# A change to a kernel

A Trainium2 kernel in raw Bass. Each change is traced through the code before it is run; then its result is given, and at the end why.

## The inputs

From the reference program:

~~~python
kernel_name = 'mk_xattn_ffn_d2_seqx_r8_ad4d0c'
~~~

The reference program's inputs, by name, type and shape:

~~~text
x: float32 [2, 512, 128]
ctx_1024: float32 [2, 77, 128]
mask_BxS2_bk0: bool [2, 77]
L0_xattn_Wq: float32 [128, 128]
L0_xattn_Wk: float32 [128, 128]
L0_xattn_Wv: float32 [128, 128]
L0_xattn_Wo: float32 [128, 128]
L0_ffn_W1: float32 [8, 512, 128]
L0_ffn_W2: float32 [8, 128, 512]
L0_ffn_Wr: float32 [8, 128]
L1_xattn_rms_scale: float32 [128]
L1_xattn_q_w: float32 [4, 128, 32]
L1_xattn_kv_w: float32 [2, 1, 128, 32]
L1_xattn_out_w: float32 [4, 32, 128]
L1_ffn_W: float32 [128, 128]
L1_ffn_Wp: float32 [32, 128]
L1_ffn_bp: float32 [32]
L1_ffn_sim: float32 [32, 4]
L1_ffn_temp: float32 [1]
L1_ffn_Wd0: float32 [1, 128]
L1_ffn_Wu0: float32 [128, 1]
L1_ffn_Wd1: float32 [2, 128]
L1_ffn_Wu1: float32 [128, 2]
L1_ffn_Wd2: float32 [4, 128]
L1_ffn_Wu2: float32 [128, 4]
L1_ffn_Wd3: float32 [8, 128]
L1_ffn_Wu3: float32 [128, 8]
~~~

## The kernel

This version passes the check below. Parts that the changes do not touch are left out, as marked.

~~~python
import concourse.bass as bass
from concourse import mybir
from contextlib import ExitStack
P = 128
B, S, D = 2, 512, 128
NT = S // P
TILES = B * NT
NQ, TQ = 4, 2
NG = 5
FIRST, COUNT, SLOT = (0, 2, 4, 6, 7), (2, 2, 2, 1, 1), (0, 0, 0, 0, 1)
SQ = TQ * P
KC = 77
KCP = 80
H0, HD0 = 16, 8
GH = 4
G0 = H0 // GH
VS = GH * HD0
NB, BK = 3, 103
KB = (0, 103, 205)
H1, HD1 = 4, 32
E, F = 8, 512
FC = F // P
E1 = 4
RANKS = [1, 2, 4, 8]
RMAX = max(RANKS)
RSUM = E1 * RMAX
PROJ = 32
LAG = 4
NH = 6
NST = 4
NY = 3
PAIRS = FC // 2
UQ = E * PAIRS
UNITS = NQ * UQ
NEVER = -(2.0 ** 100)
CLAMP = 4.605170185988091
EULER = 2.718281828459045
def columns(*widths):
    out, at = {}, 0
    for name, n in widths:
        out[name] = slice(at, at + n)
        at += n
    return out, at
# ... lines 44 to 49 left out
def fused_layers(nc, x, ctx_nat, ctx_t, ctx_4, mask, c0, w0, c1, w1, up_w, down_w, out):
# ... lines 51 to 53 left out
    ALU = mybir.AluOpType
    ACT = mybir.ActivationFunctionType
    AX = mybir.AxisListType
    UH = NB * 2
    with ExitStack() as ctx:
        def sb(name, shape, dt=fp32):
            return ctx.enter_context(nc.sbuf_tensor(name, shape, dt))
        def sem(name):
            return ctx.enter_context(nc.semaphore(name))
        def sems(name, n=B):
            return [sem(f"{name}{k}") for k in range(n)]
        PS = ctx.enter_context(nc.psum_tensor("PS", [P, 8, 512], fp32))
# ... lines 66 to 69 left out
        X = sb("X", [P, TILES, D])
        Z = sb("Z", [P, TILES, D])
        stats = sb("stats", [P, TILES, 6]); mv = sb("mv", [P, TILES, 2])
        rstd = sb("rstd", [P, TILES]); ve = sb("ve", [P, TILES]); mhalf = sb("mhalf", [P, TILES]); one = sb("one", [P, 1])
        ZT = sb("ZT", [P, B * S])
# ... lines 75 to 110 left out
        stats0_ok = sems("stats0_ok"); rstd0_ok = sems("rstd0_ok"); z0_ok = sems("z0_ok"); zt0_ps = sems("zt0_ps"); zt0_ok = sems("zt0_ok")
        stats_ok = sems("stats_ok", NG); rstd_ok = sems("rstd_ok", NG); z_ok = sems("z_ok", NQ); zt_ps = sems("zt_ps", NG); zt_ok = sems("zt_ok", NG); x_ok = sems("x_ok", NQ); x1_ok = sems("x1_ok", NG)
        warm_ok = sem("warm_ok"); consts = sem("consts"); idr_ok = sem("idr_ok"); kones = sem("kones")
        k_ps = sem("k_ps"); k_hi = sem("k_hi"); k2_ok = sem("k2_ok"); k_ok = sems("k_ok"); v_ps = sem("v_ps"); v_ok = sem("v_ok")
# ... lines 115 to 117 left out
        ont_ok = sem("ont_ok"); proj_ps = sem("proj_ps")
        w_hi = sem("w_hi"); w_up = sem("w_up"); z_hi = sems("z_hi", NQ); zsplit_ok = sems("zsplit_ok", NQ)
        lg_ps = sem("lg_ps"); lg_read = sem("lg_read"); margin = sem("margin"); gw_ok = sem("gw_ok")
        h_ps = sem("h_ps"); silu_ok = sem("silu_ok"); down_ok = sem("down_ok"); y_used = sem("y_used")
# ... lines 122 to 133 left out
        QBANK = ((1, 2, 3, 4), (1, 2, 3, 1))
# ... lines 135 to 137 left out
        QK = (7, 7, 7, 1, 4)
# ... lines 139 to 142 left out
        PD = (5, 5, 5, 1, 4)
        GD = (5, 5, 5, 6, 2)
        LAST = (5, 5, 5, 0, 3)
        UP = (5, 5, 5, 6, 5)
        ROUTES = (slice(0, 2), slice(2, 4), slice(4, 8))
        def quarter(q):
            return slice(q * TQ, (q + 1) * TQ)
        def group(g):
            return slice(FIRST[g], FIRST[g] + COUNT[g])
        def span_of(layer, g):
            return quarter(g) if layer == 1 else group(g)
        def group_columns(g):
            return slice(FIRST[g] * P, (FIRST[g] + COUNT[g]) * P)
        def slot(g, t=None):
            if t is None:
                return slice(SLOT[g] * P, (SLOT[g] + COUNT[g]) * P)
            return slice((SLOT[g] + t) * P, (SLOT[g] + t + 1) * P)
        def turn_of(layer, g):
            return layer - (g == NQ)
        def hidden_rows(u):
            k = u - (NQ - 1) * UQ
            if k < 0 or k >= 12:
                return H[:, u % NH, :]
            if k < 8:
                return flat[:, 7 * SQ + k * S:7 * SQ + (k + 1) * S]
            return Wst[:, k - 8, :]
        def columns_of(q):
            return slice(q * SQ, (q + 1) * SQ)
        def tiles(b):
            return slice(b * NT, (b + 1) * NT)
        def tokens(b):
            return slice(b * S, (b + 1) * S)
# ... lines 175 to 177 left out
            def part(cols):
                return w0[:, cols]
# ... lines 180 to 202 left out
            def link(ins, count=[0]):
                count[0] += 1
                ins.then_inc(pool_step, 1)
                pool.wait_ge(pool_step, count[0])
            def inverse_root_first(b):
                pool.wait_ge(stats0_ok[b], 1)
                nc.gpsimd.tensor_tensor(rstd[:, tiles(b)], ve[:, tiles(b)], mhalf[:, tiles(b)], ALU.pow).then_inc(rstd0_ok[b], 1)
                pool.wait_ge(rstd0_ok[b], 1)
            def inverse_root(layer, q):
                ts = span_of(layer, q)
                pool.wait_ge(stats_ok[q], turn_of(layer, q))
                nc.gpsimd.tensor_tensor(rstd[:, ts], ve[:, ts], mhalf[:, ts], ALU.pow).then_inc(rstd_ok[q], 1)
                pool.wait_ge(rstd_ok[q], turn_of(layer, q))
            def split_weights(e):
                k = e % NST
                pool.wait_ge(ld_up[k], 16 * (e // NST + 1))
                nc.gpsimd.tensor_tensor(W1hi[:, e, :], Wst[:, k, :], one[:, :].broadcast_to([P, F]), ALU.mult).then_inc(w_hi, 1)
                pool.wait_ge(w_hi, e + 1)
                nc.gpsimd.tensor_tensor(W1lo[:, e, :], Wst[:, k, :], W1hi[:, e, :].bitcast(fp32), ALU.subtract).then_inc(w_up, 1)
                pool.wait_ge(w_up, e + 1)
            def proj_norms(q):
                pool.wait_ge(pss_ok, q + 1)
                nc.gpsimd.tensor_tensor(rn[:, group(q)], ss[:, group(q)], mhalf[:, group(q)], ALU.pow).then_inc(prn_ok, 1)
                pool.wait_ge(prn_ok, q + 1)
            def low_rank_power(q):
                pool.wait_ge(d_ok, q + 1)
                nc.gpsimd.tensor_tensor(ex[:, quarter(q), :], euler[:, :, :], ex[:, quarter(q), :], ALU.pow).then_inc(ex_ok, 1)
                pool.wait_ge(ex_ok, q + 1)
# ... lines 231 to 298 left out
        def _(act):
# ... lines 300 to 303 left out
            def copy(to, source):
                return nc.scalar.activation(to, source, ACT.Copy)
            def zt_first(b):
                act.wait_ge(zt0_ps[b], 1)
                copy(ZT[:, tokens(b)], PS[:, 0, :]).then_inc(zt0_ok[b], 1)
            def q_high(b, g):
                act.wait_ge(q_ps[b], g + 1)
                copy(Qaug[0:96, b, g, :], PS[0:96, QBANK[b][g], :]).then_inc(q_hi[b], 1)
                if b:
                    copy(H[32:64, g, :], PS[32:64, QBANK[b][g], :]).then_inc(q_raw, 1)
            def k_high(n):
                act.wait_ge(k_ps, n + 1)
                copy(K2[:, 2 * n:2 * n + 2, :, :].rearrange("p g b k -> p (g b k)"), PS[0:96, 6 + n, 0:2 * B * KC]).then_inc(k_hi, 1)
            def m_rows(b):
                act.wait_ge(m_ps, b + 1)
                for g in (0, 2):
                    copy(Qaug[96:P, b, g, :], PS[32 * g:32 * g + 32, 4, :]).then_inc(m_even, 1)
            def exps(b, u):
                n = UH * b + u
                act.wait_ge(sc_ps, n + 1)
                if b:
                    act.wait_ge(pv_ok, u // 2 + 1)
                bank = 2 * (n % 2)
                nc.scalar.activation(PT[:, u, :, :], PS[0:BK, bank:bank + 2, :], ACT.Exp,
                                     scale=float(HD0) ** -0.5).then_inc(exp_ok, 1)
            def z_split(q):
                act.wait_ge(zt_ps[q], 1)
                copy(Zhi[:, columns_of(q)], PS[:, TURN1[q], 0:SQ]).then_inc(z_hi[q], 1)
                copy(ZT[:, columns_of(q)], PS[:, TURN1[q], 0:SQ]).then_inc(zt_ok[q], 1)
            def key_ones(b):
                act.wait_ge(ld_c0, 16)
                copy(Kaug[96:P, b, :, :], C0s[96:P, C0["ones"]].unsqueeze(1).broadcast_to([32, G0, GH * KC])).then_inc(kones, 1)
            k_high(0)
            k_high(1)
            zt_first(0)
            for g in range(G0):
                q_high(0, g)
            key_ones(0)
            zt_first(1)
            for g in range(G0):
                q_high(1, g)
            m_rows(0)
            for u in range(UH):
                exps(0, u)
            key_ones(1)
            act.wait_ge(t_min, 1)
            nc.scalar.activation(tscale[:, :], tscale[:, :], ACT.Exp).then_inc(t_exp, 1)
            m_rows(1)
            for u in range(UH):
                exps(1, u)
            z_split(0)
            nc.scalar.preload_act_table(ACT.Silu)
            def hidden(u):
                act.wait_ge(h_ps, u + 1)
                if u >= NH:
                    act.wait_ge(down_ok, u - NH + 1)
                nc.scalar.activation(hidden_rows(u), PS[:, u % 2, :], ACT.Silu).then_inc(silu_ok, 1)
            def half_tanh(n):
                act.wait_ge(margin, n + 1)
                nc.scalar.activation(gw[:, 0, ROUTES[n]], gw[:, 0, ROUTES[n]], ACT.Tanh, scale=0.5).then_inc(gw_ok, 1)
            def zt_copy(layer, q):
                act.wait_ge(zt_ps[q], turn_of(layer, q))
                copy(ZT[:, group_columns(q)], PS[:, (TURN2, TURN3)[layer - 2][q], slot(q)]).then_inc(zt_ok[q], 1)
            def q1_high(q):
                act.wait_ge(q1_rot, q + 1)
                copy(Q1hi[:, group_columns(q)], Qr[:, 0, slot(q)]).then_inc(q1_hi, 1)
            def exp1(q):
                act.wait_ge(rstd_ok[q], turn_of(2, q))
                for t in range(COUNT[q]):
                    k, row = FIRST[q] + t, Pn1[:, SLOT[q] + t, :]
                    act.wait_ge(sub1_ok, k + 1)
                    nc.scalar.activation(row, row, ACT.Exp, scale=rstd[:, k:k + 1]).then_inc(exp1_ok, 1)
            def turned_copy(q, t):
                act.wait_ge(tr1_ps, FIRST[q] + t + 1)
                if q:
                    act.wait_ge(pv1_ok, min(q, 3))
                copy(PT1[:, :, slot(q, t)], PS[0:KC, NAT1[q][t], :].rearrange("p (h n) -> p h n", h=H1)).then_inc(pt1_ok, 1)
            def low_rank_exp(q):
                act.wait_ge(d_ok, q + 1)
                nc.scalar.activation(ex[:, group(q), :], ex[:, group(q), :], ACT.Exp).then_inc(ex_ok, 1)
            def gated_down_copy(q):
                act.wait_ge(gd_ps, q + 1)
                copy(gdT[:, slot(q)], PS[0:RSUM, GD[q], slot(q)]).then_inc(gdt_ok, 1)
            for u in range(UNITS):
                hidden(u)
                m, k = u // UQ, u % UQ
                if m == 0:
                    if k == 7:
                        half_tanh(0)
                    if k == 10:
                        z_split(1)
                    if k == 14:
                        half_tanh(1)
                    if k == 15:
                        act.wait_ge(mn_ps, 1)
                        copy(mnT[:, :, :], PS[:, 5, 0:B * KC].rearrange("p (b k) -> p b k", b=B)).then_inc(mnt_ok, 1)
                if m == 1:
                    if k == 2:
                        z_split(2)
                    if k == 4:
                        z_split(3)
                    if k == 12:
                        half_tanh(2)
                if m >= 1:
                    if k == 5:
                        zt_copy(2, m - 1)
                    if k == 8:
                        q1_high(m - 1)
                    if k == 12:
                        exp1(m - 1)
                if 1 <= m < 3 and k == 15:
                    turned_copy(m - 1, 0)
                    turned_copy(m - 1, 1)
                if m >= 2 and k == 6:
                    zt_copy(3, m - 2)
                if k == 13 and m == 2:
                    gated_down_copy(0)
                if k == 14 and m == 3:
                    gated_down_copy(1)
            nc.scalar.preload_act_table(ACT.Exp)
            turned_copy(2, 0)
            turned_copy(2, 1)
            zt_copy(2, 3)
            q1_high(3)
            zt_copy(3, 2)
            exp1(3)
            turned_copy(3, 0)
            gated_down_copy(2)
            low_rank_exp(2)
            zt_copy(2, 4)
            q1_high(4)
            zt_copy(3, 3)
            exp1(4)
            turned_copy(4, 0)
            low_rank_exp(3)
            gated_down_copy(3)
            zt_copy(3, 4)
            low_rank_exp(4)
            gated_down_copy(4)
        @block.vector
        def _(dve):
            def link(ins, count=[0]):
                count[0] += 1
                ins.then_inc(dve_step, 1)
                dve.wait_ge(dve_step, count[0])
            def moments(span, layer, done):
                for t in range(span.start, span.stop):
                    last = nc.vector.bn_stats(stats[:, t, :], X[:, t, :])
                link(last)
                for t in range(span.start, span.stop):
                    last = nc.vector.bn_aggr(mv[:, t, :], stats[:, t, :])
                link(last)
                e1, e2 = 1e-5, 1e-6
                a, c = (HD1 * (1.0 + e2), HD1 * e1 * e2) if layer == 2 else (1.0, e1)
                nc.vector.tensor_scalar(ve[:, span], mv[:, span, 1], a, c, ALU.mult, ALU.add).then_inc(done, 1)
            def scaled(span, done):
                for t in range(span.start, span.stop):
                    last = nc.vector.tensor_scalar(Z[:, t, :], X[:, t, :], mv[:, t, 0:1], rstd[:, t:t + 1],
                                                   ALU.subtract, ALU.mult)
                last.then_inc(done, 1)
            def stats_first(b):
                dve.wait_ge(ld_x[b], 16)
                moments(tiles(b), 0, stats0_ok[b])
            def apply_first(b):
                dve.wait_ge(rstd0_ok[b], 1)
                scaled(tiles(b), z0_ok[b])
            def norm_stats(layer, q):
                if layer == 1:
                    dve.wait_ge(x_ok[q], 1)
                elif layer == 2:
                    dve.wait_ge(y_used, E * (q + 1))
                else:
                    dve.wait_ge(x1_ok[q], 1)
                moments(span_of(layer, q), layer, stats_ok[q])
            def norm_apply(layer, q):
                dve.wait_ge(rstd_ok[q], layer)
                scaled(quarter(q), z_ok[q])
            def add_to_x(span, bank, at, done):
                n = (span.stop - span.start) * P
                nc.vector.tensor_tensor(X[:, span, :], PS[:, bank, at:at + n].rearrange("p (t d) -> p t d", d=D),
                                        X[:, span, :], ALU.add).then_inc(done, 1)
            def k_low(n):
                dve.wait_ge(k_hi, n + 1)
                lo = K2[64:96, 2 * n:2 * n + 2, :, :].rearrange("p g b k -> p (g b k)")
                nc.vector.tensor_tensor(lo, PS[64:96, 6 + n, 0:2 * B * KC], lo.bitcast(fp32), ALU.subtract).then_inc(k2_ok, 1)
            def k_spread():
                dve.wait_ge(k2_ok, 2)
                dve.wait_ge(ld_c0, 16)
                nc.vector.tensor_tensor(Kaug[0:96, 0, :, :].rearrange("p g (i k) -> p g i k", i=GH), K2[:, :, 0, :].bitcast(fp32).unsqueeze(2).broadcast_to([96, G0, GH, KC]),
                                        C0s[0:96, C0["block"]].rearrange("p (i k) -> p i k", i=GH).unsqueeze(1).broadcast_to([96, G0, GH, KC]), ALU.mult).then_inc(k_ok[0], 1)
            def v_blocks(b):
                dve.wait_ge(v_ps, b + 1)
                nc.vector.tensor_tensor(V2[:, b, :, :, :], PS[0:BK, (0, 6)[b], 0:NB * D].rearrange("p (j g v) -> p j g v", j=NB, g=G0),
                                        C0s[0:BK, C0["vmask"]].rearrange("p (j v) -> p j v", j=NB).unsqueeze(2).broadcast_to([BK, NB, G0, VS]), ALU.mult).then_inc(v_ok, 1)
            def q_low(g):
                dve.wait_ge(q_hi[0], g + 1)
                lo = Qaug[32:64, 0, g, :]
                nc.vector.tensor_tensor(lo, PS[32:64, QBANK[0][g], :], lo.bitcast(fp32), ALU.subtract).then_inc(q_ok[0], 1)
            def nat_first(n):
                t, gp = n // 2, n % 2
                bank = (6, 4)[n % 2]
                dve.wait_ge(nat_ps, n + 1)
                nc.vector.tensor_reduce(negm[:, 0, t, 2 * gp:2 * gp + 2, :],
                                        PS[:, bank:bank + 2, 0:GH * KC].rearrange("p g (i k) -> p g i k", i=GH),
                                        AX.X, ALU.max, negate=True).then_inc(nat_max, 1)
            def nat_second(n):
                dve.wait_ge(nat_ps, 8 + n + 1)
                nc.vector.tensor_reduce(negm[:, 1, n // G0, n % G0, :], PS[:, 4 + n % 2, 0:GH * KC].rearrange("p (i k) -> p i k", i=GH),
                                        AX.X, ALU.max, negate=True).then_inc(nat_max, 1)
            def max_parts(b):
                dve.wait_ge(nat_max, (8, 24)[b])
                dve.wait_ge(consts, 1)
                parts = mcat[:, b, :, :].rearrange("p t (g c) -> p t g c", g=G0)
                link(nc.vector.tensor_copy(parts[:, :, :, 0:GH], negm[:, b, :, :, :]))
                nc.vector.tensor_tensor(parts[:, :, :, GH:2 * GH], negm[:, b, :, :, :], parts[:, :, :, 0:GH].bitcast(fp32), ALU.subtract).then_inc(m_cat, 1)
            def m_rows_odd(b):
                dve.wait_ge(m_ps, b + 1)
                for g in (1, 3):
                    nc.vector.tensor_copy(Qaug[96:P, b, g, :], PS[32 * g:32 * g + 32, 4, :]).then_inc(m_odd, 1)
            def normalise(q):
                dve.wait_ge(pv_ok, NB * (q // 2 + 1))
                if q >= 2:
                    dve.wait_ge(proj_ps, q - 1)
                half = slice(q % 2 * SQ, (q % 2 + 1) * SQ)
                link(nc.vector.reciprocal(rsum[:, half], PS[:, 7, half]))
                nc.vector.tensor_tensor(OnT[:, half], PS[:, 6, half], rsum[:, half], ALU.mult).then_inc(ont_ok, 1)
            def z_low(q):
                dve.wait_ge(z_hi[q], 1)
                dve.wait_ge(zt_ok[q], 1)
                nc.vector.tensor_tensor(Zlo[:, columns_of(q)], ZT[:, columns_of(q)], Zhi[:, columns_of(q)].bitcast(fp32),
                                        ALU.subtract).then_inc(zsplit_ok[q], 1)
            def first_residual(q):
                dve.wait_ge(proj_ps, q + 1)
                add_to_x(quarter(q), OUT0[q], (q == 1) * SQ, x_ok[q])
            def centre_weights():
                dve.wait_ge(wm_ps, 1)
                for n, cols in enumerate((slice(W1["q"].start, W1["qrot"].stop), slice(W1["pd"].start, W1["base"].stop))):
                    width = cols.stop - cols.start
                    last = nc.vector.tensor_tensor(W1s[:, cols], W1s[:, cols], PS[:, 5, n * 2 * D:n * 2 * D + width], ALU.subtract)
                last.then_inc(wm_ok, 1)
            def context_norms():
                dve.wait_ge(ld_ctxn, 16)
                link(nc.vector.tensor_tensor(mn[:, :, :], ctxn[:, :, :], ctxn[:, :, :], ALU.mult))
                link(nc.vector.reduce_sum(cstat[:, :], mn[:, :, :], AX.X))
                nc.vector.tensor_scalar(cstat[:, :], cstat[:, :], 1.0 / D, 1e-6, ALU.mult, ALU.add).then_inc(c_ss, 1)
            def temperature():
                dve.wait_ge(ld_w1, 16)
                nc.vector.tensor_scalar_min(tscale[:, :], W1s[:, W1["temp"]], CLAMP).then_inc(t_min, 1)
# ... lines 552 to 560 left out
            def mask_rows():
                dve.wait_ge(ld_mask, 16)
                link(nc.vector.tensor_copy(keep[:, :, :], maskw[:, :].bitcast(u8).rearrange("p (b k) -> p b k", b=B)[:, :, 0:KC]))
                link(nc.vector.memset(onesf[:, :], 1.0))
                link(nc.vector.tensor_copy(onesr[0:1, :], onesf[:, :]))
                nc.vector.tensor_scalar(fill[0:1, :, :].rearrange("p b (i k) -> p b i k", i=H1), keep[:, :, :].unsqueeze(2).broadcast_to([1, B, H1, KC]),
                                        -1.0, -NEVER, ALU.add, ALU.mult).then_inc(fill_ok, 1)
            def context_rows():
                dve.wait_ge(c_rms, 1)
                for b in range(B):
                    last = nc.vector.tensor_scalar(mn[:, b, :], ctxn[:, b, :], crms[:, b:b + 1], None, ALU.mult)
                last.then_inc(mn_ok, 1)
# ... lines 573 to 627 left out
            def logits_copy(n):
                dve.wait_ge(lg_ps, n + 1)
                ts = ROUTES[n]
                nc.vector.tensor_copy(Lg[:, ts, :], PS[:, 5, 0:(ts.stop - ts.start) * E].rearrange("p (t e) -> p t e", e=E)).then_inc(lg_read, 1)
                dve.wait_ge(lg_read, n + 1)
# ... lines 633 to 635 left out
                def bc(ap):
                    return ap.unsqueeze(2).broadcast_to([P, nt, E])
# ... lines 638 to 649 left out
                def bc(ap):
                    return ap.unsqueeze(2).broadcast_to([P, ts.stop - ts.start, E])
# ... lines 652 to 658 left out
            def gated(n):
                q, e = n // E, n % E
                dve.wait_ge(down_ok, PAIRS * (n + 1))
                if n:
                    dve.wait_ge(y_used, n)
                for k in range(COUNT[q]):
                    t = FIRST[q] + k
                    last = nc.vector.scalar_tensor_tensor(X[:, t, :], PS[:, 2 + n % NY, k * P:(k + 1) * P], gate[:, t, e:e + 1], X[:, t, :],
                                                          ALU.mult, ALU.add)
                last.then_inc(y_used, 1)
            def rotate(q):
                dve.wait_ge(q1_ps, q + 1)
                at = C1["rope"].start + FIRST[q] * P // SQ % 2 * S
                table = C1s[:, at:at + S].rearrange("p (n s) -> p n s", n=2)[:, :, slot(q)]
                link(nc.vector.tensor_tensor(Qr[:, :, slot(q)], PS[:, QK[q], :].rearrange("p (n s) -> p n s", n=2)[:, :, slot(q)], table, ALU.mult))
                nc.vector.tensor_tensor(Qr[:, 0, slot(q)], Qr[:, 0, slot(q)], Qr[:, 1, slot(q)], ALU.add).then_inc(q1_rot, 1)
            def q1_low(q):
                dve.wait_ge(q1_hi, q + 1)
                nc.vector.tensor_tensor(Q1lo[:, group_columns(q)], Qr[:, 0, slot(q)], Q1hi[:, group_columns(q)].bitcast(fp32), ALU.subtract).then_inc(q1_ok, 1)
            def subtract_max(q, t):
                dve.wait_ge(nat1_ps, FIRST[q] + t + 1)
                if q:
                    dve.wait_ge(tr1_ps, min(FIRST[q], 6))
                got = PS[:, NAT1[q][t], 0:H1 * KC].rearrange("p (i k) -> p i k", i=H1)
                most = mx1[:, FIRST[q] + t, :]
                link(nc.vector.tensor_reduce(most, got, AX.X, ALU.max))
                nc.vector.tensor_tensor(Pn1[:, SLOT[q] + t, :].rearrange("p (i k) -> p i k", i=H1), got,
                                        most.unsqueeze(2).broadcast_to([P, H1, KC]), ALU.subtract).then_inc(sub1_ok, 1)
            def normalise1(q):
                dve.wait_ge(pv1_ok, q + 1)
                if q:
                    dve.wait_ge(proj1_ps, min(q, 3))
                n, at = COUNT[q] * P, slot(q)
                link(nc.vector.reciprocal(rs1[:, at], PS[:, PV1[q], SQ:SQ + n]))
                nc.vector.tensor_tensor(OnT1[:, at], PS[:, PV1[q], 0:n], rs1[:, at], ALU.mult).then_inc(ont1_ok, 1)
            def residual1(q):
                dve.wait_ge(proj1_ps, q + 1)
                add_to_x(group(q), OUT1[q], SLOT[q] * P, x1_ok[q])
            def bc4(ap):
                return ap.unsqueeze(2).broadcast_to([P, ap.shape[1], E1])
            def projected(q):
                return PS[:, PD[q], SQ:SQ + COUNT[q] * (PROJ + RSUM + E1)].rearrange("p (t c) -> p t c", t=COUNT[q])
            def lengths(q):
                dve.wait_ge(pd_ps, q + 1)
                ts = group(q)
                dve.wait_ge(rstd_ok[q], turn_of(3, q))
                for k in range(COUNT[q]):
                    t = FIRST[q] + k
                    last = nc.vector.scalar_tensor_tensor(pj[:, t, :], projected(q)[:, k, 0:PROJ], rstd[:, t:t + 1], W1s[:, W1["bp"]], ALU.mult, ALU.add)
                link(last)
                link(nc.vector.tensor_tensor(sq[:, 0:COUNT[q], :], pj[:, ts, :], pj[:, ts, :], ALU.mult))
                link(nc.vector.reduce_sum(ss[:, ts], sq[:, 0:COUNT[q], :], AX.X))
                nc.vector.tensor_scalar_max(ss[:, ts], ss[:, ts], 1e-24).then_inc(pss_ok, 1)
            def choose_one(q):
                ts = group(q)
                dve.wait_ge(g_ok, 1)
                for k in range(COUNT[q]):
                    t = FIRST[q] + k
                    last = nc.vector.scalar_tensor_tensor(lg[:, t, :], projected(q)[:, k, PROJ + RSUM:], rstd[:, t:t + 1], offset[:, :], ALU.mult, ALU.add)
                link(last)
                link(nc.vector.reduce_max(mx[:, ts], lg[:, ts, :], AX.X))
                nc.vector.tensor_tensor(ex[:, ts, :], lg[:, ts, :], bc4(mx[:, ts]), ALU.subtract)
                link(nc.vector.tensor_tensor(eq[:, ts, :], lg[:, ts, :], bc4(mx[:, ts]), ALU.is_equal))
                link(nc.vector.tensor_tensor(eq[:, ts, :], eq[:, ts, :], C1s[:, C1["tie4"]].unsqueeze(1).broadcast_to([P, COUNT[q], E1]), ALU.mult))
                link(nc.vector.reduce_max(mx[:, ts], eq[:, ts, :], AX.X))
                link(nc.vector.tensor_tensor(eq[:, ts, :], eq[:, ts, :], bc4(mx[:, ts]), ALU.is_equal))
                nc.vector.tensor_tensor(dn[:, ts, :].rearrange("p t (e r) -> p t e r", e=E1),
                                        projected(q)[:, :, PROJ:PROJ + RSUM].rearrange("p t (e r) -> p t e r", e=E1),
                                        eq[:, ts, :].unsqueeze(3).broadcast_to([P, COUNT[q], E1, RMAX]), ALU.mult).then_inc(gd_ok, 1)
            def margins(q):
                ts = group(q)
                dve.wait_ge(gd_ok, q + 1)
                dve.wait_ge(prn_ok, q + 1)
                nc.vector.tensor_tensor(ex[:, ts, :], ex[:, ts, :], bc4(rn[:, ts]), ALU.mult).then_inc(d_ok, 1)
            def weights_one(q):
                ts = group(q)
                dve.wait_ge(ex_ok, q + 1)
                link(nc.vector.reduce_sum(lw[:, ts], ex[:, ts, :], AX.X))
                link(nc.vector.reciprocal(lw[:, ts], lw[:, ts]))
                link(nc.vector.tensor_tensor(lw[:, ts], lw[:, ts], rstd[:, ts], ALU.mult))
            def base_residual(q):
                dve.wait_ge(base_ps, q + 1)
                if q < NQ - 1:
                    dve.wait_ge(f_ps, q + 1)
                at = SQ * (q < NQ - 1)
                for k in range(COUNT[q]):
                    t = FIRST[q] + k
                    last = nc.vector.scalar_tensor_tensor(X[:, t, :], PS[:, LAST[q], at + k * P:at + (k + 1) * P], rstd[:, t:t + 1], X[:, t, :],
                                                          ALU.mult, ALU.add)
                link(last)
            def finish(q):
                dve.wait_ge(f_ps, q + 1)
                for k in range(COUNT[q]):
                    t = FIRST[q] + k
                    last = nc.vector.scalar_tensor_tensor(X[:, t, :], PS[:, UP[q], k * P:(k + 1) * P], lw[:, t:t + 1], X[:, t, :],
                                                          ALU.mult, ALU.add)
                last.then_inc(x1_ok[q], 1)
            norm_apply(1, 1)
            logits_copy(0)
            choose(0, 0)
            choose(0, 1)
            normalise(2)
            weigh(0)
            gated(0)
            weights_second()
            normalise(3)
            gated(1)
            z_low(1)
            mask_rows()
            gated(2)
            logits_copy(1)
            choose(1, 0)
            choose(1, 1)
            gated(3)
            first_residual(2)
            first_residual(3)
            context_rows()
            weigh(1)
            gated(4)
            norm_stats(1, 2)
            norm_stats(1, 3)
            gated(5)
            prepare_keys()
            norm_apply(1, 2)
            norm_apply(1, 3)
            gated(6)
            z_low(2)
            centre_weights()
            gated(7)
            norm_stats(2, 0)
            z_low(3)
            gated(8)
            logits_copy(2)
            choose(2, 0)
            gated(9)
            rotate(0)
            choose(2, 1)
            q1_low(0)
            gated(10)
            subtract_max(0, 0)
            subtract_max(0, 1)
            gated(11)
            weigh(2)
            gated(12)
            directions()
            gated(13)
            gated(14)
            normalise1(0)
            for m in range(2, NQ):
                p, r = m - 1, m - 2
                gated(E * m - 1)
                norm_stats(2, p)
                residual1(r)
                norm_stats(3, r)
                gated(E * m)
                rotate(p)
                gated(E * m + 1)
                q1_low(p)
                lengths(r)
                gated(E * m + 2)
                subtract_max(p, 0)
                subtract_max(p, 1)
                choose_one(r)
                gated(E * m + 3)
                margins(r)
                gated(E * m + 4)
                weights_one(r)
                gated(E * m + 5)
                base_residual(r)
                finish(r)
                gated(E * m + 6)
                normalise1(p)
            gated(E * NQ - 1)
            norm_stats(2, 3)
            gated(E * NQ)
            residual1(2)
            norm_stats(3, 2)
            gated(E * NQ + 1)
            rotate(3)
            gated(E * NQ + 2)
            q1_low(3)
            gated(E * NQ + 3)
            lengths(2)
            gated(E * NQ + 4)
            subtract_max(3, 0)
            choose_one(2)
            gated(E * NQ + 5)
            margins(2)
            gated(E * NQ + 6)
            weights_one(2)
            gated(E * NQ + 7)
            norm_stats(2, 4)
            normalise1(3)
            rotate(4)
            base_residual(2)
            q1_low(4)
            finish(2)
            residual1(3)
            norm_stats(3, 3)
            subtract_max(4, 0)
            lengths(3)
            choose_one(3)
            normalise1(4)
            margins(3)
            weights_one(3)
            residual1(4)
            norm_stats(3, 4)
            base_residual(3)
            finish(3)
            lengths(4)
            choose_one(4)
            margins(4)
            base_residual(4)
            weights_one(4)
            finish(4)
        @block.tensor
        def _(pe):
            def transposes_first(b):
                pe.wait_ge(z0_ok[b], 1)
                for t in range(NT):
                    last = nc.tensor.transpose(PS[:, 0, t * P:(t + 1) * P], Z[:, b * NT + t, :], ident)
                last.then_inc(zt0_ps[b], 1)
            def transposes(layer, q):
                if layer == 1:
                    pe.wait_ge(z_ok[q], 1)
                elif layer == 2:
                    pe.wait_ge(y_used, E * (q + 1))
                else:
                    pe.wait_ge(x1_ok[q], 1)
                bank = (TURN1, TURN2, TURN3)[layer - 1][q]
                if layer == 1 and q == 1:
                    pe.wait_ge(lg_read, 1)
                if layer == 1 and q == 0:
                    pe.wait_ge(m_even, 4)
                    pe.wait_ge(m_odd, 4)
                if layer == 2 and q == 0:
                    pe.wait_ge(z_hi[2], 1)
                    pe.wait_ge(zt_ok[2], 1)
                if layer == 2 and 1 <= q < 3:
                    pe.wait_ge(ont1_ok, q)
                if layer == 3 and 1 <= q < 3:
                    pe.wait_ge(x1_ok[q - 1], 2)
                if layer == 3 and q == 0:
                    pe.wait_ge(lg_read, 3)
                span = span_of(layer, q)
                for t in range(span.start, span.stop):
                    at = (t % TQ) * P
                    last = nc.tensor.transpose(PS[:, bank, at:at + P], (Z if layer == 1 else X)[:, t, :], ident)
                last.then_inc(zt_ps[q], 1)
            def idle_turns(n, bank):
                for _ in range(n):
                    nc.tensor.matmul(PS[:, bank, :], warm[:, 0:P], warm[:, :], start=True, stop=True)
            def q_proj(b, g):
                pe.wait_ge(zt0_ok[b], 1)
                if b:
                    pe.wait_ge(q_ok[0], g + 1)
                    if g == 3:
                        pe.wait_ge(q_raw, 1)
                nc.tensor.matmul(PS[0:96, QBANK[b][g], :], W0s[:, W0["q"]][:, 96 * g:96 * g + 96],
                                 ZT[:, tokens(b)], start=True, stop=True).then_inc(q_ps[b], 1)
            def nat_first(n):
                t, gp = n // 2, n % 2
                bank = (6, 4)[n % 2]
                if n == 0:
                    pe.wait_ge(k_ok[0], 1)
                if n < 2:
                    pe.wait_ge(q_ok[0], 2 * n + 2)
                else:
                    pe.wait_ge(nat_max, n - 1)
                for g in (2 * gp, 2 * gp + 1):
                    last = nc.tensor.matmul(PS[:, bank + g % 2, 0:GH * KC], Qaug[0:96, 0, g, t * P:(t + 1) * P],
                                            Kaug[0:96, 0, g, :], start=True, stop=True)
                last.then_inc(nat_ps, 1)
            def nat_second(n):
                t, g = n // G0, n % G0
                if n == 0:
                    pe.wait_ge(k_ok[1], 1)
                    pe.wait_ge(q_ok[1], G0)
                    pe.wait_ge(m_even, 2)
                    pe.wait_ge(m_odd, 2)
                if n >= 2:
                    pe.wait_ge(nat_max, 8 + n - 1)
                nc.tensor.matmul(PS[:, 4 + n % 2, 0:GH * KC], Qaug[0:96, 1, g, t * P:(t + 1) * P],
                                 Kaug[0:96, 1, g, :], start=True, stop=True).then_inc(nat_ps, 1)
            def max_rows(b):
                pe.wait_ge(m_cat, b + 1)
                pe.wait_ge(idr_ok, 1)
                for t in range(NT):
                    last = nc.tensor.matmul(PS[:, 4, t * P:(t + 1) * P], mcat[:, b, t, :], identr[:, :], start=True, stop=True)
                last.then_inc(m_ps, 1)
            def v_proj(b):
# ... lines 950 to 985 left out
            def sums(b, j):
                for g in range(G0):
                    last = nc.tensor.matmul(PS[VS * g:VS * (g + 1), 7, :], C0s[0:BK, C0["vmask"].start + j * VS:C0["vmask"].start + (j + 1) * VS],
                                            PT[:, 2 * j + g // 2, g % 2, :], start=(j == 0), stop=(j == NB - 1))
                last.then_inc(pv_ok, 1)
            def values(b, j):
                weighted_values(b, j)
                sums(b, j)
# ... lines 994 to 1010 left out
            def turned_context():
                pe.wait_ge(mn_ok, 1)
                for b in range(B):
                    last = nc.tensor.transpose(PS[:, 5, b * KC:(b + 1) * KC], mn[:, b, :], ident[0:KC, 0:KC])
                last.then_inc(mn_ps, 1)
# ... lines 1016 to 1105 left out
            def up(u):
                q, e, pair = u // UQ, u % UQ // PAIRS, u % PAIRS
                if u == 0:
                    pe.wait_ge(exp_ok, 2 * UH - 1)
                if pair == 0 and q == 0:
                    pe.wait_ge(w_up, e + 1)
                if u % UQ == 0:
# ... lines 1113 to 1115 left out
                for i in range(2):
# ... lines 1117 to 1120 left out
                    nc.tensor.matmul(to, lo, Zhi[:, columns_of(q)], start=False, stop=False)
                    if u % UQ == 0 and i == 0:
                        pe.wait_ge(zsplit_ok[q], 1)
                    last = nc.tensor.matmul(to, hi, Zlo[:, columns_of(q)], start=False, stop=(i == 1))
                last.then_inc(h_ps, 1)
            def down(u):
                n, e, pair = u // PAIRS, u % UQ // PAIRS, u % PAIRS
                tiles_now = COUNT[u // UQ]
                pe.wait_ge(silu_ok, u + 1)
                if pair == 0 and n >= NY:
                    pe.wait_ge(y_used, n - NY + 1)
                for i in range(2):
                    for t in range(tiles_now):
                        last = nc.tensor.matmul(PS[:, 2 + n % NY, t * P:(t + 1) * P], hidden_rows(u)[:, i * SQ + t * P:i * SQ + (t + 1) * P], W2s[:, e, 2 * pair + i, :],
                                                start=(pair == 0 and i == 0 and t == 0), stop=(pair == PAIRS - 1 and i == 1 and t == tiles_now - 1))
                last.then_inc(down_ok, 1)
            def last_tile_down(e):
                n = E * NQ + e
                pe.wait_ge(silu_ok, UNITS)
                pe.wait_ge(y_used, n - NY + 1)
                for pair in range(PAIRS):
                    for i in range(2):
                        last = nc.tensor.matmul(PS[:, 2 + n % NY, 0:P], hidden_rows((NQ - 1) * UQ + e * PAIRS + pair)[:, i * SQ + P:(i + 1) * SQ], W2s[:, e, 2 * pair + i, :],
                                                start=(pair == 0 and i == 0), stop=(pair == PAIRS - 1 and i == 1))
                    last.then_inc(down_ok, 1)
            def q1_proj(q):
                pe.wait_ge(zt_ok[q], turn_of(2, q))
                pe.wait_ge(wm_ok, 1)
                if 1 <= q < 3:
                    pe.wait_ge(x1_ok[q - 1], 1)
                for n, name in enumerate(("q", "qrot")):
                    to = PS[:, QK[q], n * SQ:(n + 1) * SQ][:, slot(q)]
                    last = nc.tensor.matmul(to, W1s[:, W1[name]], ZT[:, group_columns(q)], start=True, stop=True)
                last.then_inc(q1_ps, 1)
            def nat1(q):
                pe.wait_ge(q1_ok, q + 1)
                pe.wait_ge(fill_ok, 1)
                pe.wait_ge(k1_ok, 1)
                b = FIRST[q] // NT
                for t in range(COUNT[q]):
                    to = PS[:, NAT1[q][t], 0:H1 * KC]
                    at = slice((FIRST[q] + t) * P, (FIRST[q] + t + 1) * P)
                    nc.tensor.matmul(to, Q1hi[:, at], Kbhi[:, b, :], start=True, stop=False)
                    nc.tensor.matmul(to, Q1hi[:, at], Kblo[:, b, :], start=False, stop=False)
                    nc.tensor.matmul(to, Q1lo[:, at], Kbhi[:, b, :], start=False, stop=False)
                    nc.tensor.matmul(to, onesr[:, :], fill[:, b, :], start=False, stop=True).then_inc(nat1_ps, 1)
            def turn(q, t):
                pe.wait_ge(exp1_ok, FIRST[q] + t + 1)
                for h in range(H1):
                    last = nc.tensor.transpose(PS[0:KC, NAT1[q][t], h * P:(h + 1) * P], Pn1[:, SLOT[q] + t, h * KC:(h + 1) * KC], ident)
                last.then_inc(tr1_ps, 1)
            def values1(q):
                pe.wait_ge(pt1_ok, FIRST[q] + COUNT[q])
                for column in range(2):
                    for h in range(H1):
                        last = nc.tensor.matmul(PS[HD1 * h:HD1 * (h + 1), PV1[q], column * SQ:column * SQ + COUNT[q] * P], (V1[:, FIRST[q] // NT, :], ones1[:, :])[column], PT1[:, h, slot(q)],
                                                start=True, stop=True)
                last.then_inc(pv1_ok, 1)
            def out1_proj(q):
                pe.wait_ge(ont1_ok, q + 1)
                for t in range(COUNT[q]):
                    last = nc.tensor.matmul(PS[:, OUT1[q], slot(q, t)], OnT1[:, slot(q, t)], W1s[:, W1["o"]], start=True, stop=True)
                last.then_inc(proj1_ps, 1)
            def projections(q):
                pe.wait_ge(zt_ok[q], turn_of(3, q))
                pe.wait_ge(g_ok, 1)
                w = PROJ + RSUM + E1
                for t in range(COUNT[q]):
                    last = nc.tensor.matmul(PS[:, PD[q], SQ + t * w:SQ + (t + 1) * w], ZT[:, (FIRST[q] + t) * P:(FIRST[q] + t + 1) * P], W1s[:, W1["pd"]], start=True, stop=True)
                last.then_inc(pd_ps, 1)
            def gated_down_rows(q):
                pe.wait_ge(gd_ok, q + 1)
                for t in range(COUNT[q]):
                    last = nc.tensor.transpose(PS[0:RSUM, GD[q], slot(q, t)], dn[:, FIRST[q] + t, :], ident)
                last.then_inc(gd_ps, 1)
            def base_product(q):
                at = SQ * (q < NQ - 1)
                for t in range(COUNT[q]):
                    last = nc.tensor.matmul(PS[:, LAST[q], at + t * P:at + (t + 1) * P], ZT[:, (FIRST[q] + t) * P:(FIRST[q] + t + 1) * P], W1s[:, W1["base"]], start=True, stop=True)
                last.then_inc(base_ps, 1)
            def last_product(q):
                pe.wait_ge(gdt_ok, q + 1)
                if q < NQ - 1:
                    base_product(q)
                if q == NQ:
                    pe.wait_ge(x1_ok[2], 2)
                for t in range(COUNT[q]):
                    last = nc.tensor.matmul(PS[:, UP[q], t * P:(t + 1) * P], gdT[:, slot(q, t)], W1s[0:RSUM, W1["up"]], start=True, stop=True)
                last.then_inc(f_ps, 1)
            def keep_clock(n, bank=7):
                for _ in range(n):
                    nc.tensor.matmul(PS[:, bank, :], identr[:, :], W1hi[:, 0, :], start=True, stop=True)
            up(0)
            up(1)
            values(1, 2)
            router(0)
            up(2)
            up(3)
            pe.wait_ge(exp_ok, 2 * UH)
            pe.wait_ge(ld_down, 32)
            for u in range(UNITS):
                m, k = u // UQ, u % UQ
                down(u)
                if u + LAG < UNITS:
                    up(u + LAG)
                if m == 0:
                    if k == 5:
                        transposes(1, 1)
                    if k == 7:
                        router(1)
                    if k == 9:
                        out_proj(2)
                        out_proj(3)
                    if k == 10:
                        pe.wait_ge(lg_read, 2)
                        turned_context()
                    if k == 12:
                        context_keys()
                    if k == 13:
                        transposes(1, 2)
                    if k == 14:
                        weight_means()
                    if k == 15:
                        transposes(1, 3)
                if m == 1 and k == 2:
                    pe.wait_ge(wm_ok, 1)
                    router(2)
                if m >= 1:
                    if k == 1:
                        transposes(2, m - 1)
                    if k == 3:
                        q1_proj(m - 1)
                    if k == 6:
                        nat1(m - 1)
                    if k == (11, 11, 12)[m - 1]:
                        turn(m - 1, 0)
                        turn(m - 1, 1)
                    if k == (13, 13, 14)[m - 1]:
                        values1(m - 1)
                    if k == 15 and m < 3:
                        out1_proj(m - 1)
                if m >= 2:
                    if k == 2:
                        transposes(3, m - 2)
                    if k == 4:
                        projections(m - 2)
                    if k == (9, 10)[m - 2]:
                        gated_down_rows(m - 2)
                    if k == (11, 13)[m - 2]:
                        last_product(m - 2)
            last_tile_down(0)
            out1_proj(2)
            transposes(2, 3)
            last_tile_down(1)
            q1_proj(3)
            last_tile_down(2)
            transposes(3, 2)
            last_tile_down(3)
            nat1(3)
            projections(2)
            last_tile_down(4)
            last_tile_down(5)
            last_tile_down(6)
            turn(3, 0)
            last_tile_down(7)
            gated_down_rows(2)
            values1(3)
            transposes(2, 4)
            keep_clock(2)
            q1_proj(4)
            last_product(2)
            keep_clock(2)
            out1_proj(3)
            keep_clock(2)
            nat1(4)
            transposes(3, 3)
            keep_clock(2)
            turn(4, 0)
            projections(3)
            base_product(3)
            values1(4)
            keep_clock(4)
            gated_down_rows(3)
            out1_proj(4)
            last_product(3)
            keep_clock(2)
            transposes(3, 4)
            keep_clock(2)
            projections(4)
            base_product(4)
            keep_clock(6)
            gated_down_rows(4)
            last_product(4)
def kernel(**inputs):
    import numpy as np
    import concourse.bacc as bacc
    from concourse.bass_utils import run_bass_kernel_spmd as run
    a = {k: np.asarray(v) for k, v in inputs.items()}
    f4 = np.float32
    def pack(cols, width, **parts):
        out = np.zeros((P, width), f4)
        for name, (row, part) in parts.items():
            out[row:row + part.shape[0], cols[name]] = part
        return out
    row = np.arange(P)
    def block_mask(rows, per, heads):
        m = np.zeros((rows, heads, KC), f4)
        m[np.arange(rows), (np.arange(rows) // per) % heads, :] = 1
        return m.reshape(rows, -1)
    ones = np.zeros((32, GH, KC), f4)
    for i in range(GH):
        ones[i, i] = 1
        ones[GH + i, i] = 1
    vmask = np.zeros((BK, NB, GH, HD0), f4)
    for j in range(NB):
        for r in range(BK):
            if j < 2 or r:
                vmask[r, j, (KB[j] + r) // KC, :] = 1
    c0 = pack(C0, C0W, ident=(0, np.eye(P, dtype=f4)), block=(0, block_mask(96, HD0, GH)),
              ones=(96, ones.reshape(32, -1)), vmask=(0, vmask.reshape(BK, -1)))
    half = HD1 // 2
    timescale = np.power(f4(10000.0), f4(2.0 / HD1) * np.arange(half, dtype=f4)).astype(f4)
    def rope(pos):
        rad = pos.astype(f4)[None, :] / timescale[:, None]
        sin, cos = np.sin(rad), np.cos(rad)
        return np.tile(np.concatenate([cos, cos]), (H1, 1)), np.tile(np.concatenate([-sin, sin]), (H1, 1))
    qcos, qsin = rope(np.arange(KC, KC + S))
    rope_q = np.stack([qcos.reshape(D, 2, SQ), qsin.reshape(D, 2, SQ)], 2).reshape(D, 2 * S)
    kcos, ksin = rope(np.arange(KC))
    c1 = pack(C1, C1W, rope=(0, rope_q), kcos=(0, kcos), ksin=(0, ksin), block=(0, block_mask(P, HD1, H1)),
              tie8=(0, np.tile(np.arange(E, 0, -1, dtype=f4), (P, 1))), tie4=(0, np.tile(np.arange(E1, 0, -1, dtype=f4), (P, 1))))
    def thrice(w):
        w = w.T.reshape(D, G0, 1, GH * HD0)
        return np.broadcast_to(w, (D, G0, 3, GH * HD0)).reshape(D, -1)
    w0 = pack(W0, W0W, k=(0, thrice(a["L0_xattn_Wk"])), q=(0, thrice(a["L0_xattn_Wq"])),
              v=(0, a["L0_xattn_Wv"].T), o=(0, a["L0_xattn_Wo"].T))
    qw = a["L1_xattn_q_w"].transpose(1, 0, 2)
    swap = np.r_[half:HD1, 0:half]
    kw = a["L1_xattn_kv_w"][0, 0]
    downs, ups = np.zeros((D, RSUM), f4), np.zeros((RSUM, D), f4)
    for i, r in enumerate(RANKS):
        downs[:, i * RMAX:i * RMAX + r] = a[f"L1_ffn_Wd{i}"].T
        ups[i * RMAX:i * RMAX + r] = a[f"L1_ffn_Wu{i}"].T
    w1 = pack(W1, W1W, r=(0, a["L0_ffn_Wr"].T), q=(0, qw.reshape(D, -1)), qrot=(0, qw[:, :, swap].reshape(D, -1)),
              k=(0, np.tile(kw, (1, H1))), krot=(0, np.tile(kw[:, swap], (1, H1))), v=(0, a["L1_xattn_kv_w"][1, 0]),
              o=(0, a["L1_xattn_out_w"].reshape(D, D)), rms=(0, a["L1_xattn_rms_scale"][:, None]),
              pd=(0, np.concatenate([a["L1_ffn_Wp"].T, downs, np.zeros((D, E1), f4)], 1)), base=(0, a["L1_ffn_W"].T), up=(0, ups),
              bp=(0, np.tile(a["L1_ffn_bp"], (P, 1))), sim=(0, np.tile(a["L1_ffn_sim"].T.reshape(1, -1), (P, 1))),
              temp=(0, np.tile(a["L1_ffn_temp"], (P, 1))))
    up = a["L0_ffn_W1"].transpose(0, 2, 1)
    down = a["L0_ffn_W2"].reshape(E, D, FC, P).transpose(3, 0, 2, 1)
    mask = np.zeros((B, KCP), np.bool_)
    mask[:, :KC] = a["mask_BxS2_bk0"]
    arrays = {
        "x": a["x"], "ctx_nat": a["ctx_1024"].transpose(1, 0, 2), "ctx_t": a["ctx_1024"].transpose(2, 0, 1).reshape(D, B * KC),
        "ctx_4": np.tile(a["ctx_1024"].transpose(2, 0, 1), (1, 1, GH)),
        "mask": mask.view(np.uint32).reshape(1, -1),
        "c0": c0, "w0": w0, "c1": c1, "w1": w1, "up": up, "down": down,
    }
    arrays = {k: np.ascontiguousarray(v) for k, v in arrays.items()}
    nc = bacc.Bacc("TRN2", target_bir_lowering=False, num_devices=1)
    args = [nc.dram_tensor(n, v.shape, mybir.dt.from_np(v.dtype), kind="ExternalInput").ap() for n, v in arrays.items()]
    args.append(nc.dram_tensor("out", (B, S, D), mybir.dt.float32, kind="ExternalOutput").ap())
# ... lines 1384 to 1386 left out
~~~

## The check

Each version is built for the chip and then run in the instruction-level simulator with its race detector on. The run must end, and the outputs must be finite and agree with the reference within bounds. A version can fail by a data race, a semaphore race, a deadlock, NaN or inf, wrong values, a read of memory that it has not written, or a refusal by the build. The simulator fills memory that was never written with NaN and refuses most reads of bytes that still belong to an earlier tile.

## Change 1, to the kernel above

~~~diff
--- before.py
+++ after.py
@@ -409,8 +409,8 @@
                         zt_copy(2, m - 1)
                     if k == 8:
                         q1_high(m - 1)
-                    if k == 12:
-                        exp1(m - 1)
+                if 1 <= m < 3 and k == 12:
+                    exp1(m - 1)
                 if 1 <= m < 3 and k == 15:
                     turned_copy(m - 1, 0)
                     turned_copy(m - 1, 1)
@@ -421,6 +421,7 @@
                 if k == 14 and m == 3:
                     gated_down_copy(1)
             nc.scalar.preload_act_table(ACT.Exp)
+            exp1(2)
             turned_copy(2, 0)
             turned_copy(2, 1)
             zt_copy(2, 3)
@@ -827,31 +828,33 @@
                 base_residual(r)
                 finish(r)
                 gated(E * m + 6)
-                normalise1(p)
+                if m < 3:
+                    normalise1(p)
             gated(E * NQ - 1)
             norm_stats(2, 3)
             gated(E * NQ)
+            normalise1(2)
+            rotate(3)
+            gated(E * NQ + 1)
+            q1_low(3)
+            gated(E * NQ + 2)
+            gated(E * NQ + 3)
             residual1(2)
             norm_stats(3, 2)
-            gated(E * NQ + 1)
-            rotate(3)
-            gated(E * NQ + 2)
-            q1_low(3)
-            gated(E * NQ + 3)
-            lengths(2)
             gated(E * NQ + 4)
             subtract_max(3, 0)
+            gated(E * NQ + 5)
+            gated(E * NQ + 6)
+            lengths(2)
             choose_one(2)
-            gated(E * NQ + 5)
-            margins(2)
-            gated(E * NQ + 6)
-            weights_one(2)
             gated(E * NQ + 7)
             norm_stats(2, 4)
             normalise1(3)
             rotate(4)
+            margins(2)
+            q1_low(4)
+            weights_one(2)
             base_residual(2)
-            q1_low(4)
             finish(2)
             residual1(3)
             norm_stats(3, 3)
@@ -1252,10 +1255,10 @@
                         q1_proj(m - 1)
                     if k == 6:
                         nat1(m - 1)
-                    if k == (11, 11, 12)[m - 1]:
+                    if k == (11, 11, 15)[m - 1]:
                         turn(m - 1, 0)
                         turn(m - 1, 1)
-                    if k == (13, 13, 14)[m - 1]:
+                    if k == 13 and m < 3:
                         values1(m - 1)
                     if k == 15 and m < 3:
                         out1_proj(m - 1)
@@ -1269,22 +1272,23 @@
                     if k == (11, 13)[m - 2]:
                         last_product(m - 2)
             last_tile_down(0)
-            out1_proj(2)
+            values1(2)
             transposes(2, 3)
             last_tile_down(1)
             q1_proj(3)
             last_tile_down(2)
+            last_tile_down(3)
+            out1_proj(2)
+            last_tile_down(4)
+            nat1(3)
+            last_tile_down(5)
             transposes(3, 2)
-            last_tile_down(3)
-            nat1(3)
+            last_tile_down(6)
             projections(2)
-            last_tile_down(4)
-            last_tile_down(5)
-            last_tile_down(6)
+            last_tile_down(7)
             turn(3, 0)
-            last_tile_down(7)
+            values1(3)
             gated_down_rows(2)
-            values1(3)
             transposes(2, 4)
             keep_clock(2)
             q1_proj(4)
~~~

### Trace

1. The diff in order.
- ACT loop: `exp1(m - 1)` at k == 12 is now limited to m = 1, 2. It touches Pn1, rstd and exp1_ok.
- ACT tail: `exp1(2)` is added after the Exp preload and before `turned_copy(2, 0)`.
- DVE loop: `normalise1(p)` runs only for m < 3. It touches OnT1, rs1 and ont1_ok.
- DVE tail: `normalise1(2)` is added after gated(32). `rotate(3)` and `q1_low(3)` move up, while `residual1(2)` and `norm_stats(3, 2)` move after gated(35). `lengths(2)` and `choose_one(2)` go after gated(38). `margins(2)` and `weights_one(2)` go after `rotate(4)`, and `q1_low(4)` goes between them.
- PE loop: turn(2, ·) moves to k == 15 of m = 3, and values1 in the loop covers q = 0, 1 only.
- PE tail: `values1(2)` follows last_tile_down(0). out1_proj(2), nat1(3), transposes(3, 2), projections(2) and turn(3, 0) are re-ordered among the last_tile_down calls, and values1(3) now stands ahead of gated_down_rows(2).

2. exp1(2) on ACT. `act.wait_ge(rstd_ok[q], turn_of(2, q))` needs 2, and sub1_ok needs 5 and then 6. subtract_max(2, 0) and (2, 1) run on DVE after gated(26), before the tail. Could layer 3 overwrite rstd[:, 4:6] before the late exp1(2) reads it? Layer 3's pow for group 2 waits for stats_ok[2] = 3, from norm_stats(3, 2). That sits behind residual1(2), proj1_ps 3, ont1_ok 3, pv1_ok 3, pt1_ok 6 and tr1_ps 6, and turn(2, 1) waits for exp1_ok 6. The read comes first through that chain.

3. End of the PE loop, u = 63. down(63) waits for silu_ok 64. ACT's hidden(63) needs h_ps 64 (up(63) was issued at u = 59) and down_ok 58. Then turn(2, 0) waits for exp1_ok 5, which ACT supplies directly after the loop, with nothing demanded of PE beyond finished work. turned_copy(2, ·) needs pv1_ok 2, given by values1(0) and values1(1), which remain in the loop at k = 13 of m = 1, 2. No cycle arises here.

4. PE tail, first part.
- last_tile_down(0): y_used 30, met by gated(29).
- values1(2): pt1_ok 6, from turned_copy(2, 1).
- transposes(2, 3): y_used 32, from gated(31), and that needs down_ok 64.
- last_tile_down(1): y_used 31.
- q1_proj(3): zt_ok[3] = 2, from zt_copy(2, 3) on ACT.

DVE meanwhile passes gated(32) at down_ok 66, then normalise1(2) at pv1_ok 3 and proj1_ps 2, then rotate(3) at q1_ps 4. All are available. q1_proj(3) writes bank 1, last read by hidden(63); its zt_ok wait is on an ACT increment that waited on later work, and ACT is a strict FIFO in the Trainium skill's TensorE page, so that read is behind it.

5. PE tail, middle. last_tile_down(2) needs y_used 32, and (3) needs 33. out1_proj(2) needs ont1_ok 3. last_tile_down(4) needs 34, from gated(33), which stands after rotate(3). nat1(3) needs q1_ok 4, from q1_low(3), after ACT's q1_high(3). last_tile_down(5) needs 35, from gated(34). DVE then runs gated(35) (down_ok 72, from last_tile_down(3)) and residual1(2) (proj1_ps 3). transposes(3, 2) gets x1_ok[2] = 1. last_tile_down(6) needs 36 and (7) needs 37; gated(36) needs down_ok 74, from last_tile_down(4). subtract_max(3, 0) needs nat1_ps 7. projections(2) needs zt_ok[2] = 3, from zt_copy(3, 2), right after q1_high(3) on ACT. All of these resolve.

6. PE tail, later. turn(3, 0) waits for exp1_ok 7, and ACT's exp1(3) has sub1_ok 7. values1(3) waits for pt1_ok 7, from turned_copy(3, 0). gated_down_rows(2) waits for gd_ok 3; choose_one(2) has pd_ps 3 and rstd_ok[2] = 3 through lengths(2). transposes(2, 4) waits for y_used 40, from gated(39), with down_ok 80 reached. PE then passes two keep_clock matmuls and comes to q1_proj(4).

7. Does q1_proj(4) get its input? It runs `pe.wait_ge(zt_ok[q], turn_of(2, q))`, so zt_ok[4] >= 1. The only printed increment that can be first for group 4 is `zt_copy(2, 4)`. The ACT tail, unchanged there, reads: turned_copy(3, 0), gated_down_copy(2), low_rank_exp(2), zt_copy(2, 4). gated_down_copy(2) has gd_ps 3. low_rank_exp(2) holds the queue at `act.wait_ge(d_ok, q + 1)`, d_ok >= 3.

8. Who raises d_ok to 3? Only `margins(q)` does, once per call; margins(0) and margins(1) leave it at 2. The third call is margins(2). DVE's new order is norm_stats(2, 4), normalise1(3), rotate(4), margins(2), q1_low(4). normalise1(3) passes at pv1_ok 4 and proj1_ps 3. rotate(4) begins `dve.wait_ge(q1_ps, q + 1)`, so q1_ps >= 5. Its fifth increment comes from q1_proj(4), since each of q = 0..4 adds one.

9. The circle is therefore: DVE at rotate(4) waits for PE's q1_proj(4); PE there waits for ACT's zt_copy(2, 4); ACT stands before it at low_rank_exp(2) for d_ok 3; margins(2) is behind rotate(4) on DVE. Could Pool break it? Its low_rank_power waits for d_ok itself and raises ex_ok, and the ACT wait is on d_ok. In the version before, margins(2) stood between gated(37) and gated(38), ahead of rotate(4), so ACT was released. The waits are in program order on each engine, so no timing avoids the circle.

10. Other places. OnT1 reuse by normalise1(3) is held by proj1_ps 3, PT1 slot reuse by pv1_ok 3, and Pn1 reuse by tr1_ps 6. The tables NAT1, PV1, OUT1, TURN2 and TURN3 are in left-out lines, so bank sharing of the moved writes cannot be settled, and nothing is assumed about it.

11. Weighing. The wait circle of step 9 is certain on every schedule; a bank conflict from the moved PE work is only possible and not shown by the printed lines. The forecast is that three engines stop in the tail and the run does not end.

Verdict before the run: it deadlocks (chance of passing: 2 in 100).

### Result

The version deadlocked.

~~~text
DeadlockException: Deadlock detected!
simulate(): machine quiescent with 12 timeline(s) still parked — deadlock:
  Core 0: DVE waits for PE, PE waits for ACT, ACT waits for DVE.
  Core 0: DVE is stuck at I-1378 (TensorTensor, kernel.py:674): q1_ps (Sem221) is 4 and must be >= 5. PE I-2850 (Matmult, kernel.py:1156) would add 1, but comes 2 instructions after I-2848, where PE is stuck.
  Core 0: PE is stuck at I-2848 (EventSemaphore, just before kernel.py:1156): zt_ok4 (Sem153) is 0 and must be >= 1. ACT I-600 (Activation, kernel.py:305) would add 1, but comes 1 instruction after I-598, where ACT is stuck; 1 more instruction would add to it.
  Core 0: ACT is stuck at I-598 (Activation, kernel.py:383): d_ok (Sem244) is 2 and must be >= 3. DVE I-1383 (TensorTensor, kernel.py:733) would add 1, but comes 3 instructions after I-1378, where DVE is stuck; 2 more instructions would add 
~~~

## Trying a fix

Step 9 found this circle: DVE I-1378 in `rotate(4)` sees `q1_ps` 4 of 5, PE I-2848 sees `zt_ok4` 0 of 1, ACT I-598 sees `d_ok` 2 of 3. The repair must put `margins(2)` ahead of `rotate(4)`; `q1_low(4)` keeps its early place.

~~~diff
--- before.py
+++ after.py
@@ -851,6 +851,6 @@
             norm_stats(2, 4)
             normalise1(3)
+            margins(2)
             rotate(4)
-            margins(2)
             q1_low(4)
             weights_one(2)
~~~

`margins(2)` needs `gd_ok` 3 from the earlier `choose_one(2)` and `prn_ok` 3 from Pool, fed by `lengths(2)`; neither needs `rotate(4)`. ACT then passes `low_rank_exp(2)` and reaches `zt_copy(2, 4)`, which frees PE and DVE. The remaining risk is that `q1_low(4)` now lets `nat1(4)` run before `base_residual(2)` and `finish(2)` read bank 5; the left-out `NAT1` decides whether they share it. `last_product(4)` has its own `x1_ok[2]` wait, so a pass is likely. Chance of passing: 87 in 100.

The patched version passed the check.

The pass confirms that the circle is gone, with `q1_low(4)` still ahead of `weights_one(2)`; the patched version was not run on a chip. The patch cures the fault and gives up one part of the change: `rotate(4)` no longer precedes `margins(2)` and now stands behind its wait for `prn_ok`. The try says that the repair must put `margins(2)` ahead of `rotate(4)`, which is too strict: `zt_copy(2, 4)` ahead of `low_rank_exp(2)` on ACT would also cut this circle. The try is also wrong to call it new that `nat1(4)` may run before `finish(2)` reads bank 5: `q1_low(4)` stood ahead of `finish(2)` before the change too, and only its place ahead of `weights_one(2)` and `base_residual(2)` is new. The values in `NAT1` stay unknown.

## Why change 1 failed

The deciding rule comes from the code: a wait holds its own queue, and each missing increment stands later in program order on the next engine. Before the change, `margins(2)` right after gated(37) kept ACT's queue free. The Trainium skill's page on debugging hangs lists unsatisfiable semaphore waits as a cause, and its TensorE page gives ACT and DVE strict FIFO queues, so a chip would hang too (not run there).

The trace in hindsight. The forecast was right, and by the true cause. Steps 7 to 9 decided it, and they hold. The result also agrees with steps 3 to 6, since PE got as far as `q1_proj(4)`. The bank question in step 10 rested on left-out tables; the failing run does not settle it beyond the stop, while the patched version, with the same PE order, passed the check. The trace named no second fault, and the run of the patched version showed none.

To carry over. When a block that raises a semaphore is moved behind another wait on its engine, list every engine that waits for that semaphore, and check what each holds back behind that wait, including in the parts of a queue that the change leaves alone, as with ACT's `low_rank_exp(2)` ahead of `zt_copy(2, 4)`.
